# Sharing the state-drive multiplies of the selective scan between VectorE and GpSimd, with a deeper state ring and an SBUF copy of the B rows

A Trainium2 kernel in raw Bass, reviewed for correctness before it was run.

## The reference

~~~python
import numpy as np
import jax
import jax.numpy as jnp
def _softmax(x, axis=-1):
    return jax.nn.softmax(x, axis=axis)
def _gelu(x):
    return jax.nn.gelu(x, approximate=True)
def _silu(x):
    return jax.nn.silu(x)
def _sigmoid(x):
    return jax.nn.sigmoid(x)
def _layernorm(x, axis=-1, eps=1e-05):
    m = jnp.mean(x, axis=axis, keepdims=True)
    v = jnp.var(x, axis=axis, keepdims=True)
    return (x - m) / jnp.sqrt(v + eps)
def _scatter_add(tgt, idx, src, axis=0):
    return tgt.at[idx].add(src)
def _segment_sum(src, seg, n):
    return jax.ops.segment_sum(src, seg, n)
kernel_name = 'mk_flamingo_gated_d1_seqx_r8_a998d9'
def setup_inputs(seed: int=0):
    np.random.seed(seed)
    _w = jnp.asarray
    def _rec_inputs():
        import jax
        import jax.numpy as jnp
        _rk = jax.random.key(seed)
        x = 4.136e-05 + 0.9999 * jax.random.normal(jax.random.fold_in(_rk, 1), (4, 256, 256), jnp.float32)
        _lenS = 256 - jax.random.randint(jax.random.fold_in(_rk, 7), (4,), 0, max(1, 256 // 4) + 1, jnp.int32)
        _lenS2 = 256 - jax.random.randint(jax.random.fold_in(_rk, 8), (4,), 0, max(1, 256 // 4) + 1, jnp.int32)
        _ctx_1024P = jax.random.normal(jax.random.fold_in(_rk, 11), (4, 16, 128), jnp.float32)
        _ctx_1024c = jax.random.dirichlet(jax.random.fold_in(_rk, 511), 0.3 * jnp.ones((16,), jnp.float32), (4, 256))
        _ctx_1024t = jnp.einsum('bsk,bkd->bsd', _ctx_1024c, _ctx_1024P)
        _ctx_1024t = _ctx_1024t * jax.lax.rsqrt(jnp.mean(jnp.square(_ctx_1024t)) + 1e-12) * 0.953939
        ctx_1024 = -0.000292821 + 1.00034 * (_ctx_1024t + 0.3 * jax.random.normal(jax.random.fold_in(_rk, 611), (4, 256, 128), jnp.float32))
        _g = jax.random.normal(jax.random.fold_in(_rk, 9001), (2, 1), jnp.float32)
        _g = jnp.sign(_g) * jnp.maximum(jnp.abs(_g), 1.0) + (_g == 0) * 1.0
        g_xattn = _g[0]
        g_ffn = _g[1]
        return (x, ctx_1024, g_xattn, g_ffn)
    x, ctx_1024, g_xattn, g_ffn = _rec_inputs()
    def _L0_xattn_setup():
        import jax, jax.numpy as jnp
        import numpy as np
        import math
        B, L, DM = (2, 256, 128)
        DS, DC, EXP = (16, 4, 2)
        DI = EXP * DM
        DR = math.ceil(DM / 16)
        DT_MIN, DT_MAX, DT_FLOOR = (0.001, 0.1, 0.0001)
        def _ssm_forward(hidden_states, z, in_proj_w, conv_w, conv_b, x_proj_w, dt_proj_w, dt_proj_b, A_log, D):
            b = hidden_states.shape[0]
            x = jnp.einsum('ed,bld->bel', in_proj_w, hidden_states)
            xp = jnp.pad(x, ((0, 0), (0, 0), (DC - 1, 0)))
            xc = jax.lax.conv_general_dilated(xp, conv_w[:, None, :], window_strides=(1,), padding='VALID', dimension_numbers=('NCH', 'OIH', 'NCH'), feature_group_count=DI)
            u = jax.nn.silu(xc + conv_b[None, :, None])
            x_dbl = jnp.einsum('ke,bel->bkl', x_proj_w, u)
            dt_lo = x_dbl[:, :DR]
            Bm = x_dbl[:, DR:DR + DS]
            Cm = x_dbl[:, DR + DS:]
            delta = jax.nn.softplus(jnp.einsum('er,brl->bel', dt_proj_w, dt_lo) + dt_proj_b[None, :, None])
            A = -jnp.exp(A_log)
            def step(state, xs):
                d_t, B_t, C_t, u_t = xs
                dA = jnp.exp(d_t[..., None] * A)
                state = state * dA + (d_t * u_t)[..., None] * B_t[:, None, :]
                y_t = jnp.einsum('ben,bn->be', state, C_t)
                return (state, y_t)
            xs = (jnp.moveaxis(delta, -1, 0), jnp.moveaxis(Bm, -1, 0), jnp.moveaxis(Cm, -1, 0), jnp.moveaxis(u, -1, 0))
            state0 = jnp.zeros((b, DI, DS), delta.dtype)
            _, ys = jax.lax.scan(step, state0, xs)
            y = jnp.moveaxis(ys, 0, -1)
            y = y + D[None, :, None] * u
            y = y * jax.nn.silu(z)
            return jnp.swapaxes(y, 1, 2)
        key = jax.random.key(seed)
        ks = jax.random.split(key, 8)
        hidden_states = jax.random.normal(ks[0], (B, L, DM), jnp.float32)
        z = jax.random.normal(ks[1], (B, DI, L), jnp.float32)
        in_proj_w = jax.random.normal(ks[2], (DI, DM), jnp.float32) * DM ** (-0.5)
        conv_w = jax.random.normal(ks[3], (DI, DC), jnp.float32) * DC ** (-0.5)
        conv_b = jnp.zeros((DI,), jnp.float32)
        x_proj_w = jax.random.normal(ks[4], (DR + 2 * DS, DI), jnp.float32) * DI ** (-0.5)
        dt_std = DR ** (-0.5)
        dt_proj_w = jax.random.uniform(ks[5], (DI, DR), jnp.float32, -dt_std, dt_std)
        dt = jnp.exp(jax.random.uniform(ks[6], (DI,), jnp.float32) * (math.log(DT_MAX) - math.log(DT_MIN)) + math.log(DT_MIN))
        dt = jnp.clip(dt, DT_FLOOR)
        dt_proj_b = dt + jnp.log(-jnp.expm1(-dt))
        A_log = jnp.log(jnp.broadcast_to(jnp.arange(1, DS + 1, dtype=jnp.float32), (DI, DS)))
        D = jnp.ones((DI,), jnp.float32)
        return dict(hidden_states=hidden_states, z=z, in_proj_w=in_proj_w, conv_w=conv_w, conv_b=conv_b, x_proj_w=x_proj_w, dt_proj_w=dt_proj_w, dt_proj_b=dt_proj_b, A_log=A_log, D=D)
    _L0_xattn_all = _L0_xattn_setup()
    _L0_xattn_in = {k: v for k, v in _L0_xattn_all.items() if k in ('in_proj_w', 'conv_w', 'conv_b', 'x_proj_w', 'dt_proj_w', 'dt_proj_b', 'A_log', 'D')}
    del _L0_xattn_all
    def _L0_ffn_setup():
        import jax, jax.numpy as jnp
        import numpy as np
        B, S, D, M, E, K = (4, 256, 256, 512, 8, 2)
        def _routed_moe(x, gate_w, w0, w1, wo):
            T = x.shape[0]
            logits = jnp.einsum('td,de->te', x, gate_w)
            top_logits, top_idx = jax.lax.top_k(logits, K)
            top_w = jax.nn.softmax(top_logits, axis=-1)
            cw = jnp.zeros((T, E), dtype=x.dtype).at[jnp.arange(T)[:, None], top_idx].add(top_w)
            out = jnp.zeros_like(x)
            for e in range(E):
                h = jax.nn.silu(x @ w0[e]) * (x @ w1[e])
                out = out + cw[:, e:e + 1] * (h @ wo[e])
            return out
        key = jax.random.key(seed)
        ks = jax.random.split(key, 5)
        inputs = jax.random.normal(ks[0], (B, S, D), dtype=jnp.float32)
        gate_w = jax.random.normal(ks[1], (D, E), dtype=jnp.float32) * D ** (-0.5)
        w0 = jax.random.normal(ks[2], (E, D, M), dtype=jnp.float32) * D ** (-0.5)
        w1 = jax.random.normal(ks[3], (E, D, M), dtype=jnp.float32) * D ** (-0.5)
        wo = jax.random.normal(ks[4], (E, M, D), dtype=jnp.float32) * M ** (-0.5)
        decoder_segment_ids = jax.random.randint(jax.random.fold_in(key, 1), (B, S), 0, 2).astype(jnp.int32)
        decoder_positions = jnp.tile(jnp.arange(S, dtype=jnp.int32)[None, :], (B, 1))
        return {'inputs': inputs, 'gate_w': gate_w, 'w0': w0, 'w1': w1, 'wo': wo, 'decoder_segment_ids': decoder_segment_ids, 'decoder_positions': decoder_positions}
    _L0_ffn_all = _L0_ffn_setup()
    _L0_ffn_in = {k: v for k, v in _L0_ffn_all.items() if k in ('gate_w', 'w0', 'w1', 'wo', 'decoder_segment_ids', 'decoder_positions')}
    del _L0_ffn_all
    return {'x': x, 'ctx_1024': ctx_1024, 'g_xattn': g_xattn, 'g_ffn': g_ffn, 'L0_xattn_in_proj_w': _L0_xattn_in['in_proj_w'], 'L0_xattn_conv_w': _L0_xattn_in['conv_w'], 'L0_xattn_conv_b': _L0_xattn_in['conv_b'], 'L0_xattn_x_proj_w': _L0_xattn_in['x_proj_w'], 'L0_xattn_dt_proj_w': _L0_xattn_in['dt_proj_w'], 'L0_xattn_dt_proj_b': _L0_xattn_in['dt_proj_b'], 'L0_xattn_A_log': _L0_xattn_in['A_log'], 'L0_xattn_D': _L0_xattn_in['D'], 'L0_ffn_gate_w': _L0_ffn_in['gate_w'], 'L0_ffn_w0': _L0_ffn_in['w0'], 'L0_ffn_w1': _L0_ffn_in['w1'], 'L0_ffn_wo': _L0_ffn_in['wo'], 'L0_ffn_decoder_segment_ids': _L0_ffn_in['decoder_segment_ids'], 'L0_ffn_decoder_positions': _L0_ffn_in['decoder_positions']}
def reference(x, ctx_1024, g_xattn, g_ffn, L0_xattn_in_proj_w, L0_xattn_conv_w, L0_xattn_conv_b, L0_xattn_x_proj_w, L0_xattn_dt_proj_w, L0_xattn_dt_proj_b, L0_xattn_A_log, L0_xattn_D, L0_ffn_gate_w, L0_ffn_w0, L0_ffn_w1, L0_ffn_wo, L0_ffn_decoder_segment_ids, L0_ffn_decoder_positions):
    import jax
    import jax.numpy as jnp
    def _L0_xattn_ref(hidden_states, z, in_proj_w, conv_w, conv_b, x_proj_w, dt_proj_w, dt_proj_b, A_log, D):
        import jax, jax.numpy as jnp
        import numpy as np
        import math
        B, L, DM = (2, 256, 128)
        DS, DC, EXP = (16, 4, 2)
        DI = EXP * DM
        DR = math.ceil(DM / 16)
        DT_MIN, DT_MAX, DT_FLOOR = (0.001, 0.1, 0.0001)
        def _ssm_forward(hidden_states, z, in_proj_w, conv_w, conv_b, x_proj_w, dt_proj_w, dt_proj_b, A_log, D):
            b = hidden_states.shape[0]
            x = jnp.einsum('ed,bld->bel', in_proj_w, hidden_states)
            xp = jnp.pad(x, ((0, 0), (0, 0), (DC - 1, 0)))
            xc = jax.lax.conv_general_dilated(xp, conv_w[:, None, :], window_strides=(1,), padding='VALID', dimension_numbers=('NCH', 'OIH', 'NCH'), feature_group_count=DI)
            u = jax.nn.silu(xc + conv_b[None, :, None])
            x_dbl = jnp.einsum('ke,bel->bkl', x_proj_w, u)
            dt_lo = x_dbl[:, :DR]
            Bm = x_dbl[:, DR:DR + DS]
            Cm = x_dbl[:, DR + DS:]
            delta = jax.nn.softplus(jnp.einsum('er,brl->bel', dt_proj_w, dt_lo) + dt_proj_b[None, :, None])
            A = -jnp.exp(A_log)
            def step(state, xs):
                d_t, B_t, C_t, u_t = xs
                dA = jnp.exp(d_t[..., None] * A)
                state = state * dA + (d_t * u_t)[..., None] * B_t[:, None, :]
                y_t = jnp.einsum('ben,bn->be', state, C_t)
                return (state, y_t)
            xs = (jnp.moveaxis(delta, -1, 0), jnp.moveaxis(Bm, -1, 0), jnp.moveaxis(Cm, -1, 0), jnp.moveaxis(u, -1, 0))
            state0 = jnp.zeros((b, DI, DS), delta.dtype)
            _, ys = jax.lax.scan(step, state0, xs)
            y = jnp.moveaxis(ys, 0, -1)
            y = y + D[None, :, None] * u
            y = y * jax.nn.silu(z)
            return jnp.swapaxes(y, 1, 2)
        return _ssm_forward(hidden_states, z, in_proj_w, conv_w, conv_b, x_proj_w, dt_proj_w, dt_proj_b, A_log, D)
    def _L0_ffn_ref(inputs, gate_w, w0, w1, wo, decoder_segment_ids, decoder_positions):
        import jax, jax.numpy as jnp
        import numpy as np
        B, S, D, M, E, K = (4, 256, 256, 512, 8, 2)
        def _routed_moe(x, gate_w, w0, w1, wo):
            T = x.shape[0]
            logits = jnp.einsum('td,de->te', x, gate_w)
            top_logits, top_idx = jax.lax.top_k(logits, K)
            top_w = jax.nn.softmax(top_logits, axis=-1)
            cw = jnp.zeros((T, E), dtype=x.dtype).at[jnp.arange(T)[:, None], top_idx].add(top_w)
            out = jnp.zeros_like(x)
            for e in range(E):
                h = jax.nn.silu(x @ w0[e]) * (x @ w1[e])
                out = out + cw[:, e:e + 1] * (h @ wo[e])
            return out
        b, s, d = inputs.shape
        x = inputs.reshape(b * s, d)
        out = _routed_moe(x, gate_w, w0, w1, wo)
        return out.reshape(b, s, d)
    x = x + jnp.tanh(g_xattn[0]) * _L0_xattn_ref(ctx_1024, _layernorm(x, axis=-1), L0_xattn_in_proj_w, L0_xattn_conv_w, L0_xattn_conv_b, L0_xattn_x_proj_w, L0_xattn_dt_proj_w, L0_xattn_dt_proj_b, L0_xattn_A_log, L0_xattn_D)
    x = x + jnp.tanh(g_ffn[0]) * _L0_ffn_ref(_layernorm(x, axis=-1), L0_ffn_gate_w, L0_ffn_w0, L0_ffn_w1, L0_ffn_wo, L0_ffn_decoder_segment_ids, L0_ffn_decoder_positions)
    return x
_drawn_inputs = setup_inputs
def setup_inputs(seed=0):
    import zlib
    import numpy as np
    out = dict(_drawn_inputs(seed))
    spreads = {'L0_xattn_conv_b': (0.0, 0.1), 'L0_xattn_D': (1.0, 0.2)}
    factors = {}
    for name, (base, spread) in spreads.items():
        noise = np.random.default_rng([zlib.crc32(name.encode()), seed]).standard_normal(out[name].shape)
        drawn = base * np.exp(spread * noise) if base else spread * noise
        out[name] = jnp.asarray(drawn.astype(out[name].dtype))
    for name, factor in factors.items():
        out[name] = (out[name] * factor).astype(out[name].dtype)
    return out
~~~

## The kernel before

This version passed the check below.

Parts that the change does not touch are left out, as marked.

~~~python
from contextlib import ExitStack
import numpy as np
import concourse.bass as bass
from concourse import mybir
F32 = mybir.dt.float32
F32R = mybir.dt.float32r
I32 = mybir.dt.int32
U32 = mybir.dt.uint32
ALU = mybir.AluOpType
ACT = mybir.ActivationFunctionType
AX_X = mybir.AxisListType.X
P = 128
B, L, DX = 4, 256, 256
DM, DI, DS, DC, DR = 128, 256, 16, 4, 8
E, MH, TOPK = 8, 512, 2
TOK = B * L
NBLK = TOK // P
NQ = 2
QB = B // NQ
QT = QB * L
QBLK = QT // P
NT = NQ * DS * 2
SLOTS = (TOK * TOPK - E) // P + E
EPS = 1e-5
GATE_AT = (34, 35)
TURN_GZ_AT, TURN_XN_AT, ROUTER_AT, RANKS_AT = 34, 42, 47, 53
RESIDUAL_AT = (37, 38)
VARIANCE_AT = 39
RSTD_AT = 41
BEST_AT = 53
PLACE_AT = 57
ROOT_AT = 41
NORM_AT = (43, 45)
XNT_AT = (48, 50)
UNROLL = 6
DVE_EARLY, DVE_MIDDLE, DVE_W0 = 3, 5, 7
WARM = (5, 1, 4, 3)
COLS = SLOTS + SLOTS % 2
BC_HI, BC_LO = 32, 64
RING = 4
C_RING = 4
def build(nc, x, ctx_1024, g_xattn, g_ffn, in_proj_w, conv_w, conv_b, x_proj_w, dt_proj_w, dt_proj_b,
          A_log, D, gate_w, w0, w1, wo, out):
    stack = ExitStack()
    with stack:
        def sb(name, shape, dt=F32):
            return stack.enter_context(nc.sbuf_tensor(name, shape, dt))
        def sem(name):
            return stack.enter_context(nc.semaphore(name))
        at_W = -(-nc.sbuf_base // 32) * 32
        W0 = sb("W0", [P, E, 2, MH])
        W1 = sb("W1", [P, E, 2, MH])
        WO = sb("WO", [P, E, 4, DX])
        early = WO[:, :, :, :].rearrange("p e k n -> p (e k n)")
        taken = [0]
        def early_part(n):
            taken[0] += n
            return early[:, taken[0] - n:taken[0]]
        ctx_sb = early_part(NBLK * DM).rearrange("p (t d) -> p t d", t=NBLK)
        ctxT = early_part(B * (L + DC - 1)).rearrange("p (b l) -> p b l", b=B)
        tapw = early_part(2 * DC * DM).rearrange("p (h k d) -> p h k d", h=2, k=DC)
        tapwT = early_part(2 * DC * P).rearrange("p (h k e) -> p h k e", h=2, k=DC)
        sp_relu, sp_ln, sp_rest = ([early_part(QT) for h in range(2)] for _ in range(3))
        flat = lambda t: t.rearrange("p a b -> p (a b)")
        for terms, buf in ((sp_relu, flat(ctx_sb)), (sp_ln, tapw.rearrange("p h k d -> p (h k d)")), (sp_rest, flat(ctxT))):
            terms += [buf[:, h * QT:(h + 1) * QT] for h in range(2)]
        inw = early_part(2 * DM).rearrange("p (h d) -> p h d", h=2)
        inwT = early_part(2 * P)
        assert taken[0] <= E * 4 * DX
        at_W0_hi = nc.sbuf_base
        delta_sb = sb("delta_sb", [P, NQ, 2, QT])
        du_sb = sb("du_sb", [P, NQ, 2, QT])
        sel = sb("sel", [P, 2 * DS, P], F32R)
        at_W1_hi = nc.sbuf_base
        zs = sb("zs", [P, NBLK, DX])
        BC = sb("BC", [P, NQ, QT], F32R)
        C_rep = sb("C_rep", [P, C_RING, QT])
        spare_W1 = sb("spare_W1", [P, 2, DX * 4])
        xnT = sb("xnT", [P, 2, QT])
        assert at_W1_hi - at_W0_hi == nc.sbuf_base - at_W1_hi == E * 2 * MH * 4
        dA = sb("dA", [P, 2, QT])
        at_states = nc.sbuf_base
        states = sb("states", [P, RING, QT])
        at_hC = nc.sbuf_base
        hC = sb("hC", [P, 2, QT])
        at_u = nc.sbuf_base
        u = sb("u", [P, NQ, 2, QT])
        xn = u[:, :, :, :].rearrange("p q h t -> p (q h t)").rearrange("p (t d) -> p t d", t=NBLK)
        xs = sb("xs", [P, NBLK, DX])
        ident = sb("ident", [P, P])
        ones = sb("ones", [P, P])
        before = sb("before", [P, P])
        Aneg = sb("Aneg", [P, 2, DS])
        xprojT = sb("xprojT", [P, 2, BC_LO + 2 * DS])
        dtw_sb = sb("dtw_sb", [P, 2, DR])
        dtwT = sb("dtwT", [DR, 2, P])
        convw = sb("convw", [P, 2, DC])
        cols = sb("cols", [P, 3, 2])
        scratch = sb("scratch", [1, 1])
        vec_rows = sb("vec_rows", [6, P])
        gates = sb("gates", [P, 2])
# ... lines 102 to 108 left out
        gate_sb = sb("gate_sb", [P, 2, E])
        lg = sb("lg", [P, QT])
        xproj_sb = lg[0:DR + 2 * DS, 0:DX]
        skip = lg
        ended = lg[:, 0:SLOTS * E].rearrange("p (s e) -> p s e", e=E)
# ... lines 114 to 153 left out
        sp_exp = [dA[:, h, :] for h in range(2)] + [tapwT[:, h, :, :].rearrange("p k e -> p (k e)") for h in range(2)]
        delta, du = ([t[:, q, h, :] for q in range(NQ) for h in range(2)] for t in (delta_sb, du_sb))
        hid = dA
        def overlay(name, shape, offset):
            return nc.alloc_sbuf_tensor_at(name, shape, F32R, offset=offset)
        x_tile = [hC[:, 0, i * DX:(i + 1) * DX] for i in range(2)]
        row_hot = overlay("row_hot", [P, NQ * TOPK * QBLK, P], at_states)
        slot_w = hid[:, 1, 0:NQ * TOPK * QBLK * COLS].rearrange("p (n s) -> p n s", s=COLS)
        slot_id = overlay("slot_id", [P, NQ * TOPK * QBLK, COLS], at_hC + 2 * DX * 4)
        xT_hi_t = overlay("xT_hi", [P, 2, 2, P], at_states + QT * 4)
        xT_lo_t = overlay("xT_lo", [P, 2, 2, P], at_states)
        hidT_hi, hidT_lo = (overlay(n, [P, 4, P], at_states + b * QT * 4) for n, b in (("hidT_hi", 2), ("hidT_lo", 3)))
        WO_hi, WO_lo = (overlay(n, [P, 4, DX], at_u + b * 4 * DX * 4) for n, b in (("WO_hi", 0), ("WO_lo", 1)))
        xT_hi, xT_lo = ([t[:, i, :, :] for i in range(2)] for t in (xT_hi_t, xT_lo_t))
        W0_hi, W1_hi = overlay("W0_hi", [P, E, 2, MH], at_W0_hi), overlay("W1_hi", [P, E, 2, MH], at_W1_hi)
        W0_lo, W1_lo = overlay("W0_lo", [P, E, 2, MH], at_W), overlay("W1_lo", [P, E, 2, MH], at_W + E * 2 * MH * 4)
        y_tile = [lg[:, i * DX:(i + 1) * DX] for i in range(2)]
        dt_lo = xnT[0:DR, :, :]
        PD = [stack.enter_context(nc.psum_tensor(f"PD{i}", [P, 512], F32)) for i in range(2)]
        PU = [stack.enter_context(nc.psum_tensor(f"PU{i}", [P, 512], F32)) for i in range(2)]
        PY = stack.enter_context(nc.psum_tensor("PY", [P, 2, QT], F32))
        PZ = [stack.enter_context(nc.psum_tensor(f"PZ{i}", [P, 512], F32)) for i in range(2)]
        bank = [PD[0][:, :], PD[1][:, :], PU[0][:, :], PU[1][:, :], PY[:, 0, :], PY[:, 1, :], PZ[0][:, :], PZ[1][:, :]]
        xprojT_ps = [bank[3][:, h * 64:h * 64 + DR + 2 * DS] for h in range(2)]
        dtwT_ps = [bank[3][0:DR, (h + 1) * P:(h + 2) * P] for h in range(2)]
        cols_ps = bank[3][:, 3 * P:3 * P + 6]
        inwT_ps = bank[0][:, 0:2 * P]
        CONV = [bank[i] for i in (0, 1)]
        XI = [bank[i] for i in (2, 4)]
        XD = [bank[i][0:BC_LO + 2 * DS, :] for i in (5, 4)]
        DRAW = [bank[i] for i in (6, 7, 6, 7)]
        DEC, BCR = bank[0:2], bank[2:4]
        x_rows = nc.dram_tensor("x_rows", [TOK, DX], F32, kind="Internal").ap()
        ld = {n: sem("ld_" + n) for n in ("ctx", "inw", "convw", "small", "x", "gates", "w")}
        consts = sem("consts")
        tapw_ok, ctxT_ps, ctxT_ok, tapT_ps, tapT_ok = map(sem, ("tapw_ok", "ctxT_ps", "ctxT_ok", "tapT_ps", "tapT_ok"))
        smallT_ps, small_ok, Aexp_ok, Aneg_ok, sel_ok = map(sem, ("smallT_ps", "small_ok", "Aexp_ok", "Aneg_ok", "sel_ok"))
        tanh_ok, stats_ok, std_ok, rstd_ok, zs_ok = map(sem, ("tanh_ok", "stats_ok", "std_ok", "rstd_ok", "zs_ok"))
        inwT_ps_ok, inwT_ok, xi_ps = map(sem, ("inwT_ps_ok", "inwT_ok", "xi_ps"))
        taps_ok = [sem("taps_ok0"), sem("taps_ok1")]
        conv_ps, u_ok, xd_ps, dt_ok, bc_hi, bc_lo, draw_ps, abs_ok, relu_ok, sp_exp_ok, sp_ln_ok, one_plus, rest_ok, base_ok = map(
            sem, ("conv_ps", "u_ok", "xd_ps", "dt_ok", "bc_hi", "bc_lo", "draw_ps", "abs_ok", "relu_ok", "sp_exp_ok", "sp_ln_ok",
                  "one_plus", "rest_ok", "base_ok"))
        delta_ok, du_ok = sem("delta_ok"), sem("du_ok")
        dec_clear, b_ps, c_ps, c_ok = sem("dec_clear"), sem("b_ps"), sem("c_ps"), sem("c_ok")
        skip_ok, gz_ok, turned_ps = sem("skip_ok"), sem("gz_ok"), sem("turned_ps")
        exp_done, dbu_done, scan_done, hc_done, y_done = map(sem, ("exp_done", "dbu_done", "scan_done", "hc_done", "y_done"))
        row_f_ok = sem("row_f_ok")
        x_stored, row_hot_ok, slot_id_ok, table_ps, y_at_ok, x_at_ok = map(
            sem, ("x_stored", "row_hot_ok", "slot_id_ok", "table_ps", "y_at_ok", "x_at_ok"))
        x2_ok, stats2_ok, std2_ok, rstd2_ok, xn_ok, xnT_ps, xnT_ok, logit_ps = map(
            sem, ("x2_ok", "stats2_ok", "std2_ok", "rstd2_ok", "xn_ok", "xnT_ps", "xnT_ok", "logit_ps"))
        route, mask_ok, rank_ps, rank_out, egap_ok, slots_ok = map(
            sem, ("route", "mask_ok", "rank_ps", "rank_out", "egap_ok", "slots_ok"))
        table_ok, xn1_ok, xnT1_ok = sem("table_ok"), sem("xn1_ok"), sem("xnT1_ok")
        W0_hi_ok, W1_hi_ok, W0_split, W1_split, xT_split = map(sem, ("W0_hi_ok", "W1_hi_ok", "W0_split", "W1_split", "xT_split"))
        gap_ok, cols_ok = sem("gap_ok"), sem("cols_ok")
        x_in = [sem("x_in0"), sem("x_in1")]
        xT_ps, xT_ok, g_ps, u_ps, silu_ok, hid_ok, hidT_ps, hidT_ok, hidT_split, WO_ok, WO_split, y_ps, y_sb = map(
            sem, ("xT_ps", "xT_ok", "g_ps", "u_ps", "silu_ok", "hid_ok", "hidT_ps", "hidT_ok", "hidT_split", "WO_ok", "WO_split",
                  "y_ps", "y_sb"))
        y_out = [sem("y_out0"), sem("y_out1")]
        slot_hot_ok, wts_ok, slot_w_ok, w_at_ps, w_at_ok = map(sem, ("slot_hot_ok", "wts_ok", "slot_w_ok", "w_at_ps", "w_at_ok"))
        stored = sem("stored")
        block = stack.enter_context(nc.Block())
        def split(eng, W, lo, hi, hi_ok, done, experts):
# ... lines 220 to 233 left out
        def delta_and_du(eng, c):
# ... lines 235 to 237 left out
            eng.wait_ge(delta_ok, c + 1)
            eng.tensor_tensor(du[c], delta[c], u[:, c // 2, c % 2, :], ALU.mult).then_inc(du_ok, 1)
        @block.sync
        def _(sp):
# ... lines 242 to 253 left out
            for q in range(NQ):
                sp.wait_ge(xn1_ok if q else xn_ok, QBLK)
                sp.dma_start(x_rows[q * QT:(q + 1) * QT, :].rearrange("(t p) d -> p t d", p=P),
                             xn[:, q * QBLK:(q + 1) * QBLK, :]).then_inc(x_stored, 16)
                sp.wait_ge(x2_ok, (q + 1) * QB)
                sp.dma_start(out[q * QT:(q + 1) * QT, :].rearrange("(t p) d -> p t d", p=P),
                             xs[:, q * QBLK:(q + 1) * QBLK, :]).then_inc(stored, 16)
            for i in range(2):
                sp.wait_ge(y_out[i], 16 * ((SLOTS + 1 - i) // 2))
        @block.gpsimd
        def _(pool):
# ... lines 265 to 269 left out
            pool.wait_ge(consts, 2)
            hi_row, lo_row = (ident[:, at:at + 2 * DS].rearrange("p (n o) -> p n o", o=1).to_broadcast((P, 2 * DS, P)) for at in (BC_HI, BC_LO))
            pool.tensor_tensor(sel[:, :, :], hi_row, lo_row, ALU.add).then_inc(sel_ok, 1)
            pool.memset(ones[:, :], 1.0).then_inc(consts, 1)
            pool.memset(before[:, :], 1.0).then_inc(consts, 1)
            pool.memset(carry[:, :, :], 1.0).then_inc(consts, 1)
            pool.wait_ge(consts, 6)
            pool.affine_select(out=before[:, :], in_=before[:, :], compare_op=ALU.is_gt, fill=0.0, base=0,
                               pattern=[[1, P]], channel_multiplier=-1).then_inc(consts, 1)
            pool.memset(carry[:, :, 0:1], 0.0).then_inc(consts, 1)
            for tab, pattern in ((iota_e, [[0, QBLK], [1, E]]), (iota_c, [[0, 1], [1, COLS]]), (iota_k, [[0, E], [P, NBLK]]),
                                 (iota_s, [[1, SLOTS], [0, E]])):
                pool.iota(tab[:, :, :], pattern=pattern, base=0, channel_multiplier=0,
                          allow_small_or_imprecise_dtypes=True).then_inc(consts, 1)
            pool.iota(iota_row[:, :], pattern=[[1, P]], base=0, channel_multiplier=0,
                      allow_small_or_imprecise_dtypes=True).then_inc(consts, 1)
            pool.iota(result_id[:, :, :, :], pattern=[[QT, NQ], [0, TOPK], [P, QBLK]], base=1, channel_multiplier=1,
                      allow_small_or_imprecise_dtypes=True).then_inc(consts, 1)
            pool.iota(spare_id[:, :], pattern=[[0, 1]], base=TOK + 1, channel_multiplier=1,
                      allow_small_or_imprecise_dtypes=True).then_inc(consts, 1)
            def softplus_base(c):
                pool.wait_ge(relu_ok, c + 1)
                pool.wait_ge(rest_ok, c + 1)
                pool.tensor_tensor(sp_rest[c], sp_relu[c], sp_rest[c], ALU.subtract).then_inc(base_ok, 1)
            def times_C(at, end):
                for n in range(at, end):
                    pair = n // 2
                    pool.wait_ge(c_ok, pair + 1)
                    pool.wait_ge(scan_done, n + 1)
                    if n >= 2:
                        pool.wait_ge(y_done, n - 1)
                    pool.tensor_tensor(hC[:, n % 2, :], states[:, n % RING, :], C_rep[:, pair % C_RING, :], ALU.mult).then_inc(hc_done, 1)
            softplus_base(0)
            softplus_base(1)
            times_C(0, 10)
            softplus_base(2)
            times_C(10, 11)
            softplus_base(3)
            times_C(11, NT)
            split_W1(pool, range(E))
            split_W0(pool, range(DVE_W0, E))
            pool.wait_ge(x_stored, 16 * NQ)
            pool.wait_ge(x_at_ok, 1)
            def x_gather(s):
                if s >= 2:
                    pool.wait_ge(xT_ps, s - 1)
                pool.indirect_dma_start(out=x_tile[s % 2], out_offset=None, in_=x_rows,
                                        in_offset=bass.IndirectOffsetOnAxis(ap=x_at[:, s:s + 1], axis=0)).then_inc(x_in[s % 2], 16)
            for s in range(4):
                x_gather(s)
# ... lines 320 to 329 left out
        def _(act):
# ... lines 331 to 338 left out
            act.wait_ge(inwT_ps_ok, 1)
            act.activation(inwT, inwT_ps, ACT.Copy).then_inc(inwT_ok, 1)
            for h in range(2):
                act.wait_ge(tapT_ps, h + 1)
                act.activation(tapwT[:, h, :, :].rearrange("p k e -> p (k e)"), bank[6 + h], ACT.Copy).then_inc(tapT_ok, 1)
            act.wait_ge(ld["gates"], 32)
            act.activation(tg[:, :], gates[:, :], ACT.Tanh).then_inc(tanh_ok, 1)
# ... lines 346 to 353 left out
            def xnT_out(k):
                act.wait_ge(xnT_ps, k + 1)
                act.activation(xnT[:, k, :], PZ[k][:, :], ACT.Copy).then_inc(xnT_ok, 1)
            def upper_W(W, hi, e, done):
                act.activation(hi[:, e, :, :].rearrange("p k m -> p (k m)"), W[:, e, :, :].rearrange("p k m -> p (k m)"),
                               ACT.Copy).then_inc(done, 1)
            def silu_u(c):
                q, h = divmod(c, 2)
                if q:
                    act.wait_ge(taps_ok[h], DC)
                else:
                    act.wait_ge(conv_ps, c + 1)
                act.activation(u[:, q, h, :], u[:, q, h, :] if q else CONV[c], ACT.Silu, bias=cols[:, 0, h:h + 1]).then_inc(u_ok, 1)
            def silu_z(i):
                act.activation(zs[:, i, :], xs[:, i, :], ACT.Silu, bias=nmr[:, i:i + 1],
# ... lines 369 to 384 left out
            def exponent(c):
                act.wait_ge(abs_ok, c + 1)
                act.activation(sp_exp[c], sp_exp[c], ACT.Exp, scale=-1.0).then_inc(sp_exp_ok, 1)
            def logarithm(c):
                act.wait_ge(sp_exp_ok, c + 1)
                act.activation(sp_ln[c], sp_exp[c], ACT.Ln, bias=1.0).then_inc(sp_ln_ok, 1)
            def rows_hi(q):
                act.wait_ge(dt_ok, q + 1)
                act.wait_ge(consts, 3)
                act.activation(BC[0:BC_LO + 2 * DS, q, :], XD[q], ACT.Copy).then_inc(bc_hi, 1)
            def decay(at, end):
                for n in range(at, end):
                    q, pair, h = n // (2 * DS), n // 2, n % 2
                    if h == 0:
                        act.wait_ge(c_ps, pair + 1)
                        if pair >= C_RING:
                            act.wait_ge(hc_done, 2 * (pair - C_RING + 1))
                        act.activation(C_rep[:, pair % C_RING, :], BCR[(pair + 1) % 2], ACT.Copy).then_inc(c_ok, 1)
                    act.wait_ge(delta_ok, 2 * q + h + 1)
                    if n >= 2:
                        act.wait_ge(scan_done, n - 1)
                    act.activation(DEC[n % 2].rearrange("p (b l) -> p b l", b=QB)[:, :, 1:L],
                                   delta[2 * q + h].rearrange("p (b l) -> p b l", b=QB)[:, :, 1:L],
                                   ACT.Exp, scale=Aneg[:, h, pair % DS:pair % DS + 1]).then_inc(exp_done, 1)
            def root(q):
                act.wait_ge(stats2_ok, (q + 1) * (2 * QBLK + 1))
                act.activation(std[:, 1, q * QBLK:(q + 1) * QBLK], vare[:, 1, q * QBLK:(q + 1) * QBLK], ACT.Sqrt).then_inc(std2_ok, 1)
            rows_hi(0)
            rows_hi(1)
            magnitude(0)
            magnitude(1)
            exponent(0)
            exponent(1)
            logarithm(0)
            logarithm(1)
            act.wait_ge(Aneg_ok, 1)
            act.wait_ge(dec_clear, 2)
# ... lines 422 to 429 left out
            decay(7, 8)
            logarithm(2)
            decay(8, 9)
            logarithm(3)
            decay(9, ROOT_AT)
            root(0)
            act.preload_act_table_set("natural_log_exp_and_others")
            decay(ROOT_AT, NORM_AT[0])
            normed(0)
            decay(NORM_AT[0], NORM_AT[1])
            normed(1)
            decay(NORM_AT[1], XNT_AT[0])
            xnT_out(0)
            decay(XNT_AT[0], XNT_AT[1])
            xnT_out(1)
            decay(XNT_AT[1], NT)
            act.wait_ge(ld["w"], 16 * 3 * E)
            act.wait_ge(exp_done, NT)
            act.wait_ge(dbu_done, NT)
            act.wait_ge(b_ps, NT // 2)
            act.activation(scratch[:, :], std[0:1, 0, 0:1], ACT.Sqrt).then_inc(table_ok, 1)
            for e in range(6):
                upper_W(W0, W0_hi, e, W0_hi_ok)
            act.wait_ge(turned_ps, NQ * QB)
            for e in range(3):
                upper_W(W1, W1_hi, e, W1_hi_ok)
            root(1)
            act.wait_ge(xnT_ps, 2 * NQ)
            act.activation(xnT[:, 1, :], PZ[1][:, :], ACT.Copy).then_inc(xnT1_ok, 1)
            for e in range(6, E):
                upper_W(W0, W0_hi, e, W0_hi_ok)
            for e in range(3, E):
                if e == E - 1:
                    act.wait_ge(logit_ps, NQ)
                upper_W(W1, W1_hi, e, W1_hi_ok)
            act.wait_ge(gap_ok, 1)
            act.activation(egap[:, :], gap[:, :], ACT.Exp).then_inc(egap_ok, 1)
            act.wait_ge(x_stored, 16 * NQ)
            def xT_out(s, i):
                act.wait_ge(xT_ps, s + 1)
                if not (isinstance(s, int) and s < 2):
                    act.wait_ge(u_ps, s - 1)
                act.activation(xT_hi[i].rearrange("p k t -> p (k t)"), bank[6][:, i * DX:(i + 1) * DX], ACT.Copy).then_inc(xT_ok, 1)
            def silu(s, i):
                act.wait_ge(g_ps, s + 1)
                if not (isinstance(s, int) and s < 2):
                    act.wait_ge(hidT_ps, s - 1)
                act.activation(hid[:, i, :], bank[i][:, :], ACT.Silu).then_inc(silu_ok, 1)
            def hidT_out(s, i):
                act.wait_ge(hidT_ps, s + 1)
                if not (isinstance(s, int) and s < 1):
                    act.wait_ge(y_ps, s)
                act.activation(hidT_hi[:, :, :].rearrange("p k t -> p (k t)"), bank[4 + i], ACT.Copy).then_inc(hidT_ok, 1)
            def WO_out(s):
                expert = act.value_load(slot_tab[0:1, bass.ds(s, 1)], min_val=0, max_val=E - 1)
                if not (isinstance(s, int) and s < 1):
                    act.wait_ge(y_ps, s)
                for h in range(2):
                    cut = slice(2 * h, 2 * h + 2)
                    act.activation(WO_hi[:, cut, :].rearrange("p k n -> p (k n)"),
                                   WO[:, bass.ds(expert, 1), cut, :].rearrange("p o k n -> p (o k n)"), ACT.Copy).then_inc(WO_ok, 1)
            def y_out_of_bank(s, i, reused):
                act.wait_ge(y_ps, s + 1)
                if reused is not None:
                    act.wait_ge(y_out[i], reused)
                act.activation(y_tile[i], bank[7][:, i * DX:(i + 1) * DX], ACT.Copy,
                               scale=w_at[:, bass.ds(s, 1)]).then_inc(y_sb, 1)
            def expert_tile(s, i, reused):
                hidT_out(s, i)
                if not (isinstance(s, int) and s + 2 >= SLOTS):
                    xT_out(s + 2, i)
                if not (isinstance(s, int) and s < 1):
# ... lines 502 to 520 left out
        def _(pe):
# ... lines 522 to 540 left out
            for h in range(2):
                pe.transpose(xprojT_ps[h], xproj_sb[:, h * P:(h + 1) * P], ident[0:DR + 2 * DS, 0:DR + 2 * DS])
                pe.transpose(dtwT_ps[h], dtw_sb[:, h, :], ident[:, :])
            pe.transpose(cols_ps, vec_rows[:, :], ident[0:6, 0:6]).then_inc(smallT_ps, 1)
# ... lines 545 to 556 left out
                for h in range(2):
                    if q:
                        pe.wait_ge(abs_ok, h + 1)
                    pe.matmul(DRAW[2 * q + h], dtwT[:, h, :], dt_lo[:, q, :], start=True, stop=True).then_inc(draw_ps, 1)
            pe.wait_ge(small_ok, 4)
            pe.wait_ge(u_ok, 2)
            x_dbl(0)
            pe.wait_ge(u_ok, 4)
            x_dbl(1)
            delta_raw(0)
            def spread_B(pair):
                pe.wait_ge(bc_lo, pair // DS + 1)
                if pair:
                    pe.wait_ge(c_ok, pair)
                pe.matmul(BCR[pair % 2], sel[:, pair % DS, :], BC[:, pair // DS, :], start=True, stop=True).then_inc(b_ps, 1)
            def spread_C(pair):
                pe.wait_ge(bc_lo, pair // DS + 1)
                if pair:
                    pe.wait_ge(dbu_done, 2 * pair)
                pe.matmul(BCR[(pair + 1) % 2], sel[:, DS + pair % DS, :], BC[:, pair // DS, :], start=True, stop=True).then_inc(c_ps, 1)
            def sum_states(n):
                q, m, h = n // (2 * DS), n // 2 % DS, n % 2
                pe.wait_ge(hc_done, n + 1)
                if q and m == 0:
                    pe.wait_ge(gz_ok, h + 1)
                pe.matmul(PY[:, h, :], ident[:, :], hC[:, n % 2, :], start=(m == 0), stop=(m == DS - 1)).then_inc(y_done, 1)
            def through(at, end):
                for n in range(at, end):
                    ahead = n // 2 + 2
                    if ahead < NT // 2 and n % 2 == 0:
                        spread_C(ahead)
                    sum_states(n)
                    if ahead + 1 < NT // 2 and n % 2 == 0:
                        spread_B(ahead + 1)
            def turn_gz(q):
                pe.wait_ge(gz_ok, 2 * q + 2)
                if q:
                    pe.wait_ge(rank_out, 2)
                for r in range(QB):
                    for l in range(2):
                        for h in range(2):
                            mm = pe.transpose(PZ[r][:, l * DX + h * P:l * DX + (h + 1) * P],
                                              zs[:, q * QBLK + 2 * r + h, l * P:(l + 1) * P], ident[:, :])
                    mm.then_inc(turned_ps, 1)
            def turn_xn(q):
                pe.wait_ge(xn1_ok if q else xn_ok, QBLK)
                for k in range(2):
                    for r in range(QBLK):
                        mm = pe.transpose(PZ[k][:, r * P:(r + 1) * P], xn[:, q * QBLK + r, k * P:(k + 1) * P], ident[:, :])
                    mm.then_inc(xnT_ps, 1)
            def router(q):
                pe.wait_ge(xnT1_ok if q else xnT_ok, 2)
                for r in range(QBLK):
                    for k in range(2):
# ... lines 611 to 638 left out
            pe.wait_ge(ld["w"], 16 * 3 * E)
            pe.wait_ge(exp_done, NT)
            pe.wait_ge(scan_done, NT)
            turn_gz(1)
            keep_warm(WARM[0])
# ... lines 644 to 735 left out
        def _(dve):
# ... lines 737 to 739 left out
            for h in range(2):
                for k in range(DC):
                    dve.tensor_scalar(tapw[:, h, k, :], inw[:, h, :], convw[:, h, k:k + 1], None, ALU.mult).then_inc(tapw_ok, 1)
            for q in range(NQ):
                dve.wait_ge(ctxT_ps, 4 * (q + 1))
# ... lines 745 to 753 left out
            def tap(h, back):
# ... lines 755 to 757 left out
                if back == 0:
                    dve.wait_ge(xi_ps, h + 1)
                    dve.tensor_scalar(q_u, xi, w, None, ALU.mult).then_inc(taps_ok[h], 1)
                else:
                    dve.wait_ge(taps_ok[h], back)
                    dve.scalar_tensor_tensor(out=q_u[:, :, back:], in0=xi[:, :, 0:L - back], scalar=w, in1=q_u[:, :, back:],
                                             op0=ALU.mult, op1=ALU.add).then_inc(taps_ok[h], 1)
            tap(0, 0)
            tap(1, 0)
# ... lines 767 to 769 left out
            dve.scalar_tensor_tensor(out=nmr[:, :], in0=mv[:, 0, :, 0], scalar=-1.0, in1=rstd[:, 0, :],
                                     op0=ALU.mult, op1=ALU.mult).then_inc(rstd_ok, 1)
            dve.wait_ge(smallT_ps, 1)
            dve.tensor_copy(cols[:, :, :].rearrange("p v h -> p (v h)"), cols_ps).then_inc(cols_ok, 1)
            dve.memset(xprojT[:, :, DR:BC_HI], 0.0).then_inc(small_ok, 1)
            for h in range(2):
                dve.tensor_copy(xprojT[:, h, 0:DR], xprojT_ps[h][:, 0:DR])
                src = xprojT_ps[h][:, DR:DR + 2 * DS].rearrange("p (o n) -> p o n", o=1).to_broadcast((P, 2, 2 * DS))
                dve.tensor_copy(xprojT[:, h, BC_HI:].rearrange("p (r n) -> p r n", r=2), src).then_inc(small_ok, 1)
            dve.tensor_copy(dtwT[:, :, :].rearrange("r h e -> r (h e)"), bank[3][0:DR, P:3 * P]).then_inc(small_ok, 1)
# ... lines 780 to 785 left out
            def rows_lo(q):
                dve.wait_ge(bc_hi, q + 1)
                rows = slice(BC_LO, BC_LO + 2 * DS)
                dve.tensor_tensor(BC[rows, q, :], XD[q][rows, :], BC[rows, q, :], ALU.subtract).then_inc(bc_lo, 1)
            def relu(c):
# ... lines 791 to 797 left out
                                         op0=ALU.subtract, op1=ALU.subtract).then_inc(rest_ok, 1)
            dt_out(0)
            dt_out(1)
            relu(0)
            relu(1)
            rows_lo(0)
            dve.wait_ge(Aexp_ok, 1)
            dve.tensor_scalar(Aneg[:, :, :], Aneg[:, :, :], -1.0, None, ALU.mult).then_inc(Aneg_ok, 1)
            rows_lo(1)
            for i in range(2):
                dve.memset(DEC[i].rearrange("p (b l) -> p b l", b=QB)[:, :, 0:1], 0.0).then_inc(dec_clear, 1)
            rounding(0)
            rounding(1)
            delta_and_du(dve, 0)
            delta_and_du(dve, 1)
            def drive(n):
                q, pair, h = n // (2 * DS), n // 2, n % 2
                dve.wait_ge(b_ps, pair + 1)
                dve.wait_ge(du_ok, 2 * q + h + 1)
                if n >= RING:
                    dve.wait_ge(hc_done, n - RING + 1)
                dve.tensor_tensor(states[:, n % RING, :], BCR[pair % 2], du[2 * q + h], ALU.mult).then_inc(dbu_done, 1)
            def scan(n):
                dve.wait_ge(exp_done, n + 1)
                dve.wait_ge(dbu_done, n + 1)
                dve.tensor_tensor_scan(states[:, n % RING, :], DEC[n % 2], states[:, n % RING, :], 0.0,
                                       ALU.mult, ALU.add).then_inc(scan_done, 1)
            def through(at, end):
                for n in range(at, end):
                    if n + 1 < NT:
                        drive(n + 1)
                    scan(n)
            def gated(q, h, it):
                dve.wait_ge(y_done, NT // NQ * q + 2 * DS - 1 + h)
                if it:
                    dve.wait_ge(gz_ok, it)
                yb = PY[:, bass.ds(h, 1), :].rearrange("p o t -> p (o t)")
                uh = u[:, q, bass.ds(h, 1), :].rearrange("p o t -> p (o t)")
                dve.scalar_tensor_tensor(out=skip[:, :], in0=uh, scalar=cols[:, 2, bass.ds(h, 1)], in1=yb,
                                         op0=ALU.mult, op1=ALU.add).then_inc(skip_ok, 1)
                dve.wait_ge(skip_ok, it + 1)
                zh = zs[:, :, :].rearrange("p (r h) l -> p h r l", h=2)[:, bass.ds(h, 1), 2 * q:2 * q + 2, :].rearrange("p o r l -> p (o r) l")
                dve.tensor_tensor(zh, skip[:, :].rearrange("p (r l) -> p r l", r=QB), zh, ALU.mult).then_inc(gz_ok, 1)
            def residual(q, r):
                b = q * QB + r
                dve.wait_ge(turned_ps, b + 1)
                xb = xs[:, 2 * b:2 * b + 2, :].rearrange("p t d -> p (t d)")
                dve.scalar_tensor_tensor(out=xb, in0=PZ[r][:, :], scalar=tg[:, 0:1], in1=xb,
                                         op0=ALU.mult, op1=ALU.add).then_inc(x2_ok, 1)
                dve.wait_ge(x2_ok, b + 1)
                for i in range(2 * b, 2 * b + 2):
# ... lines 849 to 857 left out
            def normed(q):
# ... lines 859 to 862 left out
                dve.scalar_tensor_tensor(out=nmr[:, cut], in0=mv[:, 1, cut, 0], scalar=-1.0, in1=rstd[:, 1, cut],
                                         op0=ALU.mult, op1=ALU.mult).then_inc(rstd2_ok, 1)
            steps = [0]
            def link(ins):
# ... lines 867 to 899 left out
            def places(q):
# ... lines 901 to 959 left out
                if last:
# ... lines 961 to 964 left out
                    dve.wait_ge(slot_hot_ok, 1)
                    dve.tensor_tensor(slot_id[:, :, :], slot_w, wide(of_n(result_id)), ALU.mult).then_inc(slot_id_ok, 1)
            drive(0)
            through(0, 2)
# ... lines 969 to 1002 left out
            for i in range(QBLK, NBLK):
                dve.tensor_scalar(xn[:, i, :], xs[:, i, :], mv[:, 1, i, 0:1], rstd[:, 1, i:i + 1],
                                  ALU.subtract, ALU.mult).then_inc(xn1_ok, 1)
            dve.wait_ge(xnT_ps, 2 * NQ - 1)
            dve.tensor_copy(xnT[:, 0, :], PZ[0][:, :]).then_inc(xnT1_ok, 1)
# ... lines 1008 to 1029 left out
            link(dve.tensor_scalar(wts[:, :, 0, :], by_q(eden), tg[:, 1:2], None, ALU.mult))
            dve.tensor_tensor(wts[:, :, 1, :], wts[:, :, 0, :], by_q(egap), ALU.mult).then_inc(wts_ok, 1)
            dve.wait_ge(wts_ok, 1)
            of_wts = wts[:, :, :, :].rearrange("p q k t -> p (q k t)").rearrange("p (n o) -> p n o", o=1)
            dve.tensor_tensor(slot_w, slot_w, of_wts.to_broadcast((P, NQ * TOPK * QBLK, COLS)), ALU.mult).then_inc(slot_w_ok, 1)
            split_W0(dve, range(DVE_MIDDLE, DVE_W0))
            def split_x(s, i):
# ... lines 1037 to 1039 left out
            def hidden(s, i):
                dve.wait_ge(silu_ok, s + 1)
                dve.wait_ge(u_ps, s + 1)
                dve.tensor_tensor(hid[:, i, :], bank[2 + i][:, :], hid[:, i, :], ALU.mult).then_inc(hid_ok, 1)
            def split_hidT(s, i):
                dve.wait_ge(hidT_ok, s + 1)
# ... lines 1046 to 1074 left out
INPUTS = ("x", "ctx_1024", "g_xattn", "g_ffn", "L0_xattn_in_proj_w", "L0_xattn_conv_w", "L0_xattn_conv_b",
          "L0_xattn_x_proj_w", "L0_xattn_dt_proj_w", "L0_xattn_dt_proj_b", "L0_xattn_A_log", "L0_xattn_D",
          "L0_ffn_gate_w", "L0_ffn_w0", "L0_ffn_w1", "L0_ffn_wo")
def kernel(**inputs):
# ... lines 1079 to 1082 left out
    for name in INPUTS:
        a = np.ascontiguousarray(inputs[name])
        arrays["in_" + name] = a
        args.append(nc.dram_tensor("in_" + name, a.shape, mybir.dt.from_np(a.dtype), kind="ExternalInput").ap())
    out = nc.dram_tensor("out", (TOK + P, DX), F32, kind="ExternalOutput").ap()
# ... lines 1088 to 1091 left out
~~~

## The change

The scan loop is bound by VectorE, which multiplies B by du and runs the scan for each of 64 half-pairs. The change moves the odd-half multiply of 21 of the 32 pairs to GpSimd. ScalarE copies the spread B row from PSUM into a two-slot `B_rep`, because GpSimd cannot read PSUM, and GpSimd drives three steps ahead of its C multiply. The state ring grows from 4 to 6 slots using the space of `spare_W1`, and the `dbu_done` counts are restated as VectorE drives only, with `pool_dbu` and `b_copied` beside them.

~~~diff
--- before.py
+++ after.py
@@ -36,10 +36,19 @@
 DVE_EARLY, DVE_MIDDLE, DVE_W0 = 3, 5, 7
 WARM = (5, 1, 4, 3)
 COLS = SLOTS + SLOTS % 2
 BC_HI, BC_LO = 32, 64
-RING = 4
+RING = 6
 C_RING = 4
+B_RING = 2
+DRIVE_AHEAD = 3
+POOL_PAIRS = tuple(pair for pair in range(NT // 2) if pair % 3)
+def pool_driven(n):
+    return n % 2 == 1 and n // 2 in POOL_PAIRS
+def dve_drives(n):
+    return sum(not pool_driven(i) for i in range(n))
+def pool_drives(n):
+    return sum(pool_driven(i) for i in range(n))
 def build(nc, x, ctx_1024, g_xattn, g_ffn, in_proj_w, conv_w, conv_b, x_proj_w, dt_proj_w, dt_proj_b,
           A_log, D, gate_w, w0, w1, wo, out):
     stack = ExitStack()
     with stack:
@@ -74,14 +83,16 @@
         at_W1_hi = nc.sbuf_base
         zs = sb("zs", [P, NBLK, DX])
         BC = sb("BC", [P, NQ, QT], F32R)
         C_rep = sb("C_rep", [P, C_RING, QT])
-        spare_W1 = sb("spare_W1", [P, 2, DX * 4])
+        B_rep = sb("B_rep", [P, B_RING, QT])
+        states_more = sb("states_more", [P, RING - 4, QT])
         xnT = sb("xnT", [P, 2, QT])
         assert at_W1_hi - at_W0_hi == nc.sbuf_base - at_W1_hi == E * 2 * MH * 4
         dA = sb("dA", [P, 2, QT])
         at_states = nc.sbuf_base
-        states = sb("states", [P, RING, QT])
+        states = sb("states", [P, 4, QT])
+        state = [states[:, i, :] for i in range(4)] + [states_more[:, i, :] for i in range(RING - 4)]
         at_hC = nc.sbuf_base
         hC = sb("hC", [P, 2, QT])
         at_u = nc.sbuf_base
         u = sb("u", [P, NQ, 2, QT])
@@ -194,8 +205,9 @@
         conv_ps, u_ok, xd_ps, dt_ok, bc_hi, bc_lo, draw_ps, abs_ok, relu_ok, sp_exp_ok, sp_ln_ok, one_plus, rest_ok, base_ok = map(
             sem, ("conv_ps", "u_ok", "xd_ps", "dt_ok", "bc_hi", "bc_lo", "draw_ps", "abs_ok", "relu_ok", "sp_exp_ok", "sp_ln_ok",
                   "one_plus", "rest_ok", "base_ok"))
         delta_ok, du_ok = sem("delta_ok"), sem("du_ok")
+        b_copied, pool_dbu = sem("b_copied"), sem("pool_dbu")
         dec_clear, b_ps, c_ps, c_ok = sem("dec_clear"), sem("b_ps"), sem("c_ps"), sem("c_ok")
         skip_ok, gz_ok, turned_ps = sem("skip_ok"), sem("gz_ok"), sem("turned_ps")
         exp_done, dbu_done, scan_done, hc_done, y_done = map(sem, ("exp_done", "dbu_done", "scan_done", "hc_done", "y_done"))
         row_f_ok = sem("row_f_ok")
@@ -290,16 +302,25 @@
             def softplus_base(c):
                 pool.wait_ge(relu_ok, c + 1)
                 pool.wait_ge(rest_ok, c + 1)
                 pool.tensor_tensor(sp_rest[c], sp_relu[c], sp_rest[c], ALU.subtract).then_inc(base_ok, 1)
+            def drive(n):
+                q, pair, h = n // (2 * DS), n // 2, n % 2
+                pool.wait_ge(b_copied, pool_drives(n + 1))
+                pool.wait_ge(du_ok, 2 * q + h + 1)
+                if n >= RING:
+                    pool.wait_ge(hc_done, n - RING + 1)
+                pool.tensor_tensor(state[n % RING], B_rep[:, pool_drives(n) % B_RING, :], du[2 * q + h], ALU.mult).then_inc(pool_dbu, 1)
             def times_C(at, end):
                 for n in range(at, end):
                     pair = n // 2
+                    if n + DRIVE_AHEAD < NT and pool_driven(n + DRIVE_AHEAD):
+                        drive(n + DRIVE_AHEAD)
                     pool.wait_ge(c_ok, pair + 1)
                     pool.wait_ge(scan_done, n + 1)
                     if n >= 2:
                         pool.wait_ge(y_done, n - 1)
-                    pool.tensor_tensor(hC[:, n % 2, :], states[:, n % RING, :], C_rep[:, pair % C_RING, :], ALU.mult).then_inc(hc_done, 1)
+                    pool.tensor_tensor(hC[:, n % 2, :], state[n % RING], C_rep[:, pair % C_RING, :], ALU.mult).then_inc(hc_done, 1)
             softplus_base(0)
             softplus_base(1)
             times_C(0, 10)
             softplus_base(2)
@@ -399,8 +420,14 @@
                         act.wait_ge(c_ps, pair + 1)
                         if pair >= C_RING:
                             act.wait_ge(hc_done, 2 * (pair - C_RING + 1))
                         act.activation(C_rep[:, pair % C_RING, :], BCR[(pair + 1) % 2], ACT.Copy).then_inc(c_ok, 1)
+                    elif pool_driven(n + 2):
+                        k = pool_drives(n + 2)
+                        act.wait_ge(b_ps, pair + 2)
+                        if k >= B_RING:
+                            act.wait_ge(pool_dbu, k - B_RING + 1)
+                        act.activation(B_rep[:, k % B_RING, :], BCR[(pair + 1) % 2], ACT.Copy).then_inc(b_copied, 1)
                     act.wait_ge(delta_ok, 2 * q + h + 1)
                     if n >= 2:
                         act.wait_ge(scan_done, n - 1)
                     act.activation(DEC[n % 2].rearrange("p (b l) -> p b l", b=QB)[:, :, 1:L],
@@ -444,9 +471,9 @@
             xnT_out(1)
             decay(XNT_AT[1], NT)
             act.wait_ge(ld["w"], 16 * 3 * E)
             act.wait_ge(exp_done, NT)
-            act.wait_ge(dbu_done, NT)
+            act.wait_ge(dbu_done, dve_drives(NT))
             act.wait_ge(b_ps, NT // 2)
             act.activation(scratch[:, :], std[0:1, 0, 0:1], ACT.Sqrt).then_inc(table_ok, 1)
             for e in range(6):
                 upper_W(W0, W0_hi, e, W0_hi_ok)
@@ -571,9 +598,11 @@
                 pe.matmul(BCR[pair % 2], sel[:, pair % DS, :], BC[:, pair // DS, :], start=True, stop=True).then_inc(b_ps, 1)
             def spread_C(pair):
                 pe.wait_ge(bc_lo, pair // DS + 1)
                 if pair:
-                    pe.wait_ge(dbu_done, 2 * pair)
+                    pe.wait_ge(dbu_done, dve_drives(2 * pair))
+                    if pair - 1 in POOL_PAIRS:
+                        pe.wait_ge(b_copied, pool_drives(2 * pair))
                 pe.matmul(BCR[(pair + 1) % 2], sel[:, DS + pair % DS, :], BC[:, pair // DS, :], start=True, stop=True).then_inc(c_ps, 1)
             def sum_states(n):
                 q, m, h = n // (2 * DS), n // 2 % DS, n % 2
                 pe.wait_ge(hc_done, n + 1)
@@ -812,20 +841,25 @@
             delta_and_du(dve, 1)
             def drive(n):
                 q, pair, h = n // (2 * DS), n // 2, n % 2
                 dve.wait_ge(b_ps, pair + 1)
+                if pair in POOL_PAIRS:
+                    dve.wait_ge(b_copied, pool_drives(n + 2))
                 dve.wait_ge(du_ok, 2 * q + h + 1)
                 if n >= RING:
                     dve.wait_ge(hc_done, n - RING + 1)
-                dve.tensor_tensor(states[:, n % RING, :], BCR[pair % 2], du[2 * q + h], ALU.mult).then_inc(dbu_done, 1)
+                dve.tensor_tensor(state[n % RING], BCR[pair % 2], du[2 * q + h], ALU.mult).then_inc(dbu_done, 1)
             def scan(n):
                 dve.wait_ge(exp_done, n + 1)
-                dve.wait_ge(dbu_done, n + 1)
-                dve.tensor_tensor_scan(states[:, n % RING, :], DEC[n % 2], states[:, n % RING, :], 0.0,
+                if pool_driven(n):
+                    dve.wait_ge(pool_dbu, pool_drives(n + 1))
+                else:
+                    dve.wait_ge(dbu_done, dve_drives(n + 1))
+                dve.tensor_tensor_scan(state[n % RING], DEC[n % 2], state[n % RING], 0.0,
                                        ALU.mult, ALU.add).then_inc(scan_done, 1)
             def through(at, end):
                 for n in range(at, end):
-                    if n + 1 < NT:
+                    if n + 1 < NT and not pool_driven(n + 1):
                         drive(n + 1)
                     scan(n)
             def gated(q, h, it):
                 dve.wait_ge(y_done, NT // NQ * q + 2 * DS - 1 + h)
~~~

## The check

The check is the build for the chip, then a run in the instruction-level simulator with its race detector on. The run must end, and the outputs must be finite and agree with the reference within bounds. The ways it can end:

A. it passes
B. a data race: two accesses to the same memory (SBUF, PSUM or DRAM) that nothing orders, a PSUM bank conflict among them
C. a semaphore race: a wait that different increments can meet, or an increment or clear that is not ordered with a wait and can change what the wait sees
D. deadlock or hang: instructions wait on each other for ever, whether the build finds the cycle, the simulator stops, or the run times out
E. NaN or inf turns up in an output or on the way
F. wrong values: finite, but they differ from the reference by more than the check allows
G. a read of memory that was never written or still holds another tile's data, or an access out of bounds
H. the build refuses the kernel: no space, an operand or instruction that the hardware rules do not allow, or a check of the builder such as low-precision accumulation
I. the chip stops the program with an error

## The review, before the run

**Counts.** NT = 64. `POOL_PAIRS` is the 21 pairs not divisible by 3, so GpSimd drives n = 3, 5, 9, 11, …, 59, 63. VectorE drives 43, ending at n = 62. `b_copied` and `pool_dbu` end at 21, `dbu_done` at 43. Each has one incrementing engine.

**Layout.** `B_rep` (4096 bytes) plus `states_more` (4096) replaces `spare_W1` (8192), so the size assert holds. The last users of states 0–3 are n = 60–63, as before. `B_rep` and `states_more` lie under `W1_hi` experts 5 and 6. Those are written after `act.wait_ge(turned_ps, NQ * QB)`, which follows `gz_ok`, `y_done` 64 and `hc_done` 64. Safe.

**State ring.** Both drives wait `hc_done >= n - 5`, the C multiply of n-6. `scan` waits `pool_dbu` or `dve_drives(n + 1)` as the driver requires. `times_C` waits `scan_done`. Safe.

**B_rep.** Copy k waits `pool_dbu >= k - 1`, which releases slot k-2. The drive waits `b_copied >= pool_drives(n + 1)` = k+1. Safe.

**PSUM banks.** VectorE's even drive waits `b_copied`, so it never reads the B bank beside ScalarE. `spread_C` waits for the VectorE drives and the copy before it overwrites that bank. `spread_B` still waits `c_ok`. Safe.

**Deadlock.** The start works: C copy 0, spread_B(1), copy in decay(1), drive(3), times_C(0). In general drive(n) before times_C(n-3) needs the copy in decay(n-2). That copy needs spread_B, issued after sum_states(n-7), and scans only up to n-5. The `softplus_base` pauses at 10 and 11 hold VectorE no earlier than the old four-slot ring did. The stops at 34, 42 and 47 also resolve.

**Indices.** `pool_driven(65)` is false, so decay(63) copies nothing. GpSimd's operands are all SBUF.

**Least trusted: releasing `du_sb` to `W0_hi`.** `W0_hi` is laid over `delta_sb`, `du_sb` and `sel`, at 4096 bytes per expert. Expert 2 covers bytes 8192–12288 (`du_sb`, q = 0). Expert 3 covers 12288–16384 (`du_sb`, q = 1). ScalarE overwrites these in `for e in range(6): upper_W(W0, W0_hi, e, W0_hi_ok)`.

The old `act.wait_ge(dbu_done, NT)` covered every reader of `du`. The new `act.wait_ge(dbu_done, dve_drives(NT))` covers 43 VectorE reads, ending at n = 62. GpSimd's drive(63) also reads `du[3]`, bytes 14336–16384, inside expert 3.

The other waits on ScalarE do not cover drive(63):
- `exp_done` counts ScalarE's own work, and `b_ps` counts PE's spreads.
- Its last `pool_dbu` wait is the copy for k = 20 in decay(61), which asks for 19. Drive(63) is increment 21.
- decay(63) waits `scan_done >= 62`, which is scan(61). Through scan(59) that carries `pool_dbu` 20, still one short. Only scan(63) waits for 21.
- The last `hc_done` wait in the C copy is 56, and drive(62) carries 57. Drive(63) is issued after times_C(59), so it comes after `hc_done` 60.
- `turned_ps`, which would order it, is waited on only after the six copies.

So ScalarE's write of `W0_hi[:, 3]` and GpSimd's read of `du_sb[:, 1, 1, :]` are unordered. The deeper ring also lets GpSimd be several multiplies behind here. A wait for `pool_dbu >= pool_drives(NT)` beside the `dbu_done` wait would close it.

**Numerics.** The products are the same fp32 multiplies, so accuracy is not a concern if ordering holds.

Chances: A 7%, B 84%, C 2%, D 3%, E 0.5%, F 1.5%, G 1%, H 1%, I 0%.
Forecast: B.

## The result

The version failed with a data race.

~~~text
RaceCondition: Single-core race (core 0)
WRITE(W0_hi_57) without proper synchronization with prior op READ(du_sb) which is Pool instruction #106, but this WRITE is only synchronized with Pool instructions through #103.
Prior Instruction I-459 :  PL TensorTensor wait:S[hc_done]>=58 out=[dt.float32@states_set+1536:[[2048, 128], [1, 512]]] in=[dt.float32@B_rep_set:[[1024, 128], [1, 512]], dt.float32@du_sb_set+1536:[[2048, 128], [1, 512]]] op=AluOpType.mult  update:S[pool_dbu]++1
Current Instruction I-1139 : ACT Activation out=[dt.float32r@W0_hi_57_set+3072:[[8192, 128], [1, 1024]]] in=[dt.float32@W0_set+3072:[[8192, 128], [1, 1024]], 0, 1, 0] func=ActivationFunctionType.Copy  update:S[W0_hi_ok]++1
~~~

## The repair

A later version passed the same check. Against the failing version:

~~~diff
--- before.py
+++ after.py
@@ -467,18 +467,19 @@
             normed(1)
             decay(NORM_AT[1], XNT_AT[0])
             xnT_out(0)
             decay(XNT_AT[0], XNT_AT[1])
             xnT_out(1)
             decay(XNT_AT[1], NT)
             act.wait_ge(ld["w"], 16 * 3 * E)
             act.wait_ge(exp_done, NT)
             act.wait_ge(dbu_done, dve_drives(NT))
+            act.wait_ge(pool_dbu, pool_drives(NT))
             act.wait_ge(b_ps, NT // 2)
             act.activation(scratch[:, :], std[0:1, 0, 0:1], ACT.Sqrt).then_inc(table_ok, 1)
             for e in range(6):
                 upper_W(W0, W0_hi, e, W0_hi_ok)
             act.wait_ge(turned_ps, NQ * QB)
             for e in range(3):
                 upper_W(W1, W1_hi, e, W1_hi_ok)
             root(1)
             act.wait_ge(xnT_ps, 2 * NQ)
~~~

## Why

**The fault.** `W0_hi` is an overlay at `at_W0_hi`, over `delta_sb`, `du_sb` and `sel`. In each partition, counted from `at_W0_hi`, `delta_sb` takes bytes 0–8192 and `du_sb` takes 8192–16384. One expert of `W0_hi` is 4096 bytes, so expert 3 covers 12288–16384, which is the q = 1 half of `du_sb`.

Before the change only VectorE multiplied by `du` in the scan loop. `act.wait_ge(dbu_done, NT)` therefore covered all 64 of those reads before ScalarE copied into `W0_hi`.

The change gives GpSimd 21 of the 64 multiplies and counts them on `pool_dbu`. ScalarE's wait became `act.wait_ge(dbu_done, dve_drives(NT))`, which is 43 VectorE drives, the last at n = 62. GpSimd's drive at n = 63 also reads `du[3]`, and no wait that ScalarE makes before those copies covers it.

**Reading the message.**
- The prior instruction waits for `hc_done` >= 58. The wait in `drive` is `n - RING + 1`, and with RING = 6 this gives n = 63.
- Its output offset 1536 is slot 63 % 6 = 3. Its `B_rep` offset 0 is slot 20 % 2 = 0. Its `du_sb` offset 1536 is q = 1, h = 1.
- The current instruction writes 1024 elements of `W0_hi` from offset 3072, which is expert 3. Bytes 14336–16384 are common to both.
- If the Pool numbers leave waits out, #106 is drive(63), #105 the C multiply of 59, #104 that of 58 and #103 that of 57. The numbers are too small to include the two or three waits of every `times_C` trip.

**Why ScalarE knows only up to #103.** The furthest chain runs through PE. At n = 58, `through` issues `spread_C(31)` before `sum_states(58)`, hence after `sum_states(57)`, which waited for `hc_done` 58. ScalarE's decay(62) waits for `c_ps` 32, the increment of `spread_C(31)`. This carries the multiply of n = 57.

The other chains reach no further. `scan_done` 62 carries `pool_dbu` 20 through scan(59). `dbu_done` 43 and `b_ps` 32 each carry `hc_done` 57. Drive(63) comes after the multiply of n = 59, three GpSimd instructions beyond #103.

**The repair.** One line is added: `act.wait_ge(pool_dbu, pool_drives(NT))`. It waits for 21, and drive(63) is increment 21, so every GpSimd drive has finished reading `du` before the copies begin. This is a real order between reader and writer, so it cures the fault and does not merely quiet the detector.

It closes no cycle. Drive(63) needs `b_copied` 21, and ScalarE issues that copy in decay(61), ahead of the new wait in its own stream. The repaired version passed the check. The rest of the printed hunk is context.

**What the evidence does not settle.** The message names one race, so the failing run itself says nothing of others; the passing run of the repaired version does. Whether the failing version would have produced wrong numbers was not run.

## On a chip

It can do harm on a chip: the Trainium skill ("Trainium Architecture — The Big Picture") says that engines run independently and that unsynchronised access to the same memory is a real hazard, so a late GpSimd would multiply by weights instead of `du` and spoil the last state of half 1 for q = 1. By the code, ScalarE runs the `Sqrt` and three expert copies before the one that overlaps, so GpSimd may often win the race. No chip run is shown.

## The review in hindsight

The review was right in letter, place and repair. The deciding step was to treat the narrowed wait as a release of memory rather than a count: "The new `act.wait_ge(dbu_done, dve_drives(NT))` covers 43 VectorE reads, ending at n = 62. GpSimd's drive(63) also reads `du[3]`". It had also laid out the overlay in bytes to find expert 3, the one the tool named.

One flaw is real but did not matter. The list of other waits dismissed one with "`b_ps` counts PE's spreads" and named no `hc_done` beyond "drive(62) carries 57". It left out `c_ps` and did not follow PE's own order.

decay(62) waits for `c_ps` 32, and `spread_C(31)` comes after `sum_states(57)`, which waited for `hc_done` 58. ScalarE therefore knows one C multiply more than the review said, which fits the tool's #103. To rule out an order, every wait has to be followed through the engine that signals it. Here the result still stops short of drive(63).

## What to carry to other kernels

When part of an engine's work moves to another engine with its own semaphore, list every wait on the old semaphore and ask which memory it released, not only which results it announced. A wait restated with a smaller count may still match its increments exactly and yet no longer cover all readers of a buffer that is overlaid later. Check the last trip of the moved work in particular, because earlier trips are often covered by chains through other engines.
